# A change to a kernel

A Trainium2 kernel in raw Bass. Each change is traced through the code before it is run; then its result is given, and at the end why.

## The inputs

From the reference program:

~~~python
kernel_name = 'mk_gnn_resnorm_d2_gnn_r8_8d16bc'
~~~

The reference program's inputs, by name, type and shape:

~~~text
x: float32 [6250, 256]
src: int32 [100000]
dst: int32 [100000]
edge_type_8: int32 [100000]
L0_gnn_W1l: float32 [256, 256]
L0_gnn_b1l: float32 [256]
L0_gnn_W1r: float32 [256, 256]
L0_gnn_W2l: float32 [256, 256]
L0_gnn_b2l: float32 [256]
L0_gnn_W2r: float32 [256, 256]
L1_gnn_weight: float32 [8, 256, 256]
L1_gnn_gamma: float32 [256]
L1_gnn_beta: float32 [256]
~~~

## The kernel

This version passes the check below. Parts that the changes do not touch are left out, as marked.

~~~python
import numpy as np
import concourse.bass as bass
from concourse import mybir
from contextlib import ExitStack
P = 128
N_NODES = 6250
D = 256
N_EDGES = 100000
RELS = 8
EPS = 1e-5
BLOCKS = -(-N_NODES // P)
LAST_ROWS = N_NODES - (BLOCKS - 1) * P
WHOLE_TILES = N_EDGES // P
LAST_EDGES = N_EDGES - WHOLE_TILES * P
QUAD = 4
RUN = 4
G_SLOTS = QUAD * RUN
RUNS = -(-N_EDGES // (P * G_SLOTS))
QUADS = RUNS * RUN
TILES = QUADS * QUAD
VISITS = QUADS + BLOCKS - 1
CHUNKS = -(-TILES // P)
BOUNDS = BLOCKS + 1
KC = D // P
GROUP = 7
GROUPS = BLOCKS // GROUP
FAR = 1 << 16
SAGE = 3
VT = VISITS * QUAD
HALF = VT // 2
HALF_RELS = RELS // 2
SOURCE_LOTS = ((0, 4), (4, CHUNKS))
assert GROUPS * GROUP == BLOCKS and RUNS % 2 == 1 and HALF <= 512 and QUADS * QUAD * P > N_EDGES
def build_gnn(nc, x, src, dst, rel, W1l, b1l, W1r, W2l, b2l, W2r, Wrel, gamma, beta, out):
    fp32, bf16, i32 = mybir.dt.float32, mybir.dt.bfloat16, mybir.dt.int32
    ALU = mybir.AluOpType
    ACT = mybir.ActivationFunctionType
    ds = bass.ds
    tables = [x] + [nc.dram_tensor(f"node_table_{n}", [BLOCKS * P, D], fp32) for n in range(1, SAGE)]
    rel_table = nc.dram_tensor("node_relation_table", [BLOCKS * P * RELS, D], fp32)
    ctx = ExitStack()
    with ctx:
        def sb(name, shape, dt):
            return ctx.enter_context(nc.sbuf_tensor(name, shape, dt))
        def sem(name):
            return ctx.enter_context(nc.semaphore(name))
        X = sb("X", [P, BLOCKS, D], fp32)
        H = sb("H", [P, BLOCKS, D], fp32)
        G = sb("G", [P, G_SLOTS, D], fp32)
        M = sb("M", [P, 2, QUAD, P], fp32)
        rel_dst = sb("rel_dst", [P, VT], fp32)
        node_idx = sb("node_idx", [P, CHUNKS * P], i32)
        rel_idx = sb("rel_idx", [P, CHUNKS * P], i32)
        run_idx = sb("run_idx", [P, 2, G_SLOTS], i32)
        stage = sb("stage", [P, 2, RELS * D], fp32)
        ident = sb("ident", [P, P], fp32)
        ones = sb("ones", [P, P], fp32)
        zrow = sb("zrow", [1, 2 * D], bf16)
        node_iota = sb("node_iota", [P, P], bf16)
        eps = sb("eps", [P, 1], fp32)
        ones_col = sb("ones_col", [P, 1], fp32)
        bounds = sb("bounds", [1, BOUNDS], i32)
        rdeg = sb("rdeg", [P, BLOCKS], fp32)
        mean = sb("mean", [P, D], fp32)
        h_now = sb("h_now", [P, D], fp32)
        x1_now = sb("x1_now", [P, D], fp32)
        turned = sb("turned", [P, 2 * KC, P], fp32)
        x1T = sb("x1T", [P, KC, P], fp32)
        wT = [sb(f"wT{n}", [P, KC, D], fp32) for n in range(4)]
        biases = sb("biases", [1, 2, D], fp32)
# ... lines 71 to 79 left out
        def scratch(n, dt=fp32):
            at, taken[0] = taken[0], taken[0] + n
            return flat[:, at:at + n].bitcast(dt) if dt != fp32 else flat[:, at:at + n]
        EC = CHUNKS * P
# ... lines 84 to 101 left out
        banks = ctx.enter_context(nc.psum_tensor("banks", [P, 8, 512], fp32))
        AGG, TURN, LIN, REL = 0, 2, 3, 4
        pads = sem("pads")
        xpad = sem("xpad")
        made = sem("made")
# ... lines 107 to 120 left out
        node_idx_ready = sem("node_idx_ready")
        rel_idx_ready = sem("rel_idx_ready")
# ... lines 123 to 131 left out
        weights_turned = sem("weights_turned")
        weights_ready = sem("weights_ready")
        g_in = [sem(f"g_in{k}") for k in range(RUN)]
        run_copied = sem("run_copied")
        quad_free = sem("quad_free")
        m_ready = sem("m_ready")
        m_free = sem("m_free")
        agg_done = sem("agg_done")
        deg_clamped = sem("deg_clamped")
        deg_ready = sem("deg_ready")
        agg_read = sem("agg_read")
        turn_done = sem("turn_done")
        turn_read = sem("turn_read")
        lin_done = sem("lin_done")
        lin_read = sem("lin_read")
        table_out = sem("table_out")
        y_stats = sem("y_stats")
        y_moments = sem("y_moments")
        y_root = sem("y_root")
# ... lines 151 to 154 left out
        x1T_ready = sem("x1T_ready")
        rel_done = sem("rel_done")
        low_taken = sem("low_taken")
        high_taken = sem("high_taken")
        rel_out = [sem("rel_out0"), sem("rel_out1")]
# ... lines 160 to 177 left out
        def wait_apart(eng, semaphore, value):
            if not isinstance(value, int):
                value = eng.to_reg(value)
            eng.wait_ge(made, 1)
            eng.wait_ge(semaphore, value)
        def over_blocks(eng, steps, peel=1):
            deep = max(lag for lag, _ in steps)
            first = deep + peel
            last = first + (BLOCKS - first) // 2 * 2
            def blocks(i, parity, known):
                for lag, step in steps:
                    if not known or 0 <= i - lag < BLOCKS:
                        step(i - lag, (parity - lag) & 1)
            for i in range(first):
                blocks(i, i & 1, True)
            with eng.Fori(first, last - 1, 2) as i:
                blocks(i, first & 1, False)
                blocks(i + 1, (first + 1) & 1, False)
            for i in range(last, BLOCKS + deep):
                blocks(i, i & 1, True)
        def is_first(j):
            return isinstance(j, int) and j == 0
        def ahead(j, k):
            return min(j + k, BLOCKS) if isinstance(j, int) else j + k
        block = ctx.enter_context(nc.Block())
        @block.sync
        def _(sp):
            whole = (CHUNKS - 1) * P * P
            tail = WHOLE_TILES - (CHUNKS - 1) * P
            def load(eng, arr, to, loaded):
                to3 = to.rearrange("p (c e) -> p c e", e=P)
                eng.dma_start(to3[:, 0:CHUNKS - 1, :],
                              arr[0:whole].rearrange("(c t e) -> t c e", t=P, e=P)).then_inc(loaded, 16)
                eng.dma_start(to3[0:tail, CHUNKS - 1, :],
                              arr[whole:whole + tail * P].rearrange("(t e) -> t e", e=P)).then_inc(loaded, 16)
                eng.dma_start(to3[tail:tail + 1, CHUNKS - 1, 0:LAST_EDGES],
                              arr[whole + tail * P:N_EDGES].rearrange("(t e) -> t e", t=1)).then_inc(loaded, 16)
# ... lines 215 to 219 left out
            for g in range(GROUPS):
                b0, nb = g * GROUP, GROUP - (g == GROUPS - 1)
                sp.dma_start(X[:, b0:b0 + nb, :], x[b0 * P:(b0 + nb) * P, :].rearrange(
                    "(b p) d -> p b d", p=P)).then_inc(x_in[g], 16)
            sp.dma_start(X[0:LAST_ROWS, BLOCKS - 1, :], x[(BLOCKS - 1) * P:N_NODES, :]).then_inc(x_in[GROUPS - 1], 16)
            for w, to in zip((W1l, W1r, W2l, W2r), w_in):
                sp.dma_start(to, w.rearrange("(o p) i -> p o i", p=P)).then_inc(weights_in, 16)
            for k in range(KC):
                sp.dma_start(wrel[:, k, :].rearrange("p (r o) -> p r o", r=RELS),
                             Wrel[:, k * P:(k + 1) * P, :].rearrange("r p o -> p r o")).then_inc(consts_in, 16)
            sp.dma_start(biases[0:1, 0, :], b1l.rearrange("(a d) -> a d", a=1)).then_inc(consts_in, 16)
            sp.dma_start(biases[0:1, 1, :], b2l.rearrange("(a d) -> a d", a=1)).then_inc(consts_in, 16)
            for to, v in ((gamma_b, gamma), (beta_b, beta)):
                sp.dma_start(to, v.rearrange("(a d) -> a d", a=1).to_broadcast([P, D])).then_inc(norm_in, 16)
            for n in range(SAGE):
                before = n * BLOCKS
                def write_h(j, parity):
                    sp.wait_ge(lin_read, j + (before + 1))
                    sp.dma_start(tables[n + 1][ds(j * P, P), :], H[:, j, :]).then_inc(table_out, 16)
                def write_relations(j, parity):
                    sp.wait_ge(low_taken, j + 1)
                    sp.wait_ge(high_taken, j + 1)
                    sp.dma_start(rel_table[ds(j * P * RELS, P * RELS), :].rearrange("(p r) c -> p (r c)", r=RELS),
                                 stage[:, parity, :]).then_inc(rel_out[parity], 16)
                over_blocks(sp, [(0, write_h if n < SAGE - 1 else write_relations)])
            for g in range(GROUPS):
                b0, nb = g * GROUP, GROUP - (g == GROUPS - 1)
                sp.wait_ge(normed, GROUP * (g + 1))
                sp.dma_start(out[b0 * P:(b0 + nb) * P, :].rearrange("(b p) d -> p b d", p=P),
                             H[:, b0:b0 + nb, :]).then_inc(out_done[g % 2], 16)
            sp.dma_start(out[(BLOCKS - 1) * P:N_NODES, :], H[0:LAST_ROWS, BLOCKS - 1, :]).then_inc(out_done[1], 16)
            sp.wait_ge(out_done[0], 16 * ((GROUPS + 1) // 2))
            sp.wait_ge(out_done[1], 16 * (GROUPS // 2 + 1))
        @block.gpsimd
        def _(pool):
            gp = nc.gpsimd
            for to, v in ((dst_i, FAR), (src_i, 0), (typ_i, 0)):
                gp.memset(to[:, (CHUNKS - 1) * P:], v).then_inc(pads, 1)
            gp.memset(X[:, BLOCKS - 1, :], 0.0).then_inc(xpad, 1)
            gp.memset(ident[:, :], 0.0).then_inc(made, 1)
            gp.memset(ones[:, :], 1.0).then_inc(made, 1)
            pool.wait_ge(made, 1)
            gp.affine_select(out=ident[:, :], in_=ident[:, :], compare_op=ALU.not_equal, fill=1.0, base=0,
                             pattern=[[-1, P]], channel_multiplier=1).then_inc(made, 1)
            def count(to, width, step, base, by_partition):
                gp.iota(to, pattern=[[step, width]], base=base, channel_multiplier=by_partition,
                        allow_small_or_imprecise_dtypes=True).then_inc(made, 1)
            count(thresholds, 64, P, 0, 0)
            gp.iota(visit_iota.rearrange("p (w i) -> p w i", i=QUAD), pattern=[[1, VISITS], [0, QUAD]], base=0,
                    channel_multiplier=0, allow_small_or_imprecise_dtypes=True).then_inc(made, 1)
            count(column_iota, VT, 1, 0, 0)
            count(tile_iota, CHUNKS, P, -QUAD, 1)
            gp.iota(fourth_i, pattern=[[0, 1]], base=0, channel_multiplier=1).then_inc(made, 1)
            count(part_iota, 1, 1, 0, 1)
            count(node_iota[:, :], P, 1, -P, 0)
            gp.memset(minus_block, -float(P)).then_inc(made, 1)
            gp.memset(zrow[:, :], 0.0).then_inc(made, 1)
            gp.memset(ones_col[:, :], 1.0).then_inc(made, 1)
            gp.memset(eps[:, :], EPS).then_inc(made, 1)
            pool.wait_ge(node_idx_ready, len(SOURCE_LOTS))
            for n in range(SAGE + 1):
                idx = node_idx if n < SAGE else rel_idx
                table = tables[n] if n < SAGE else rel_table
                copies = n * RUNS
                freed = n * (QUADS - 1)
                if 0 < n < SAGE:
                    pool.wait_ge(table_out, 16 * BLOCKS * n)
                elif n == SAGE:
                    pool.wait_ge(rel_idx_ready, len(SOURCE_LOTS))
                    for parity in range(2):
                        pool.wait_ge(rel_out[parity], 16 * ((BLOCKS + 1 - parity) // 2))
                def gathers(run, parity, first=False, last=False):
                    pool.wait_ge(run_copied, run + (copies + 1))
                    for s in range(G_SLOTS):
                        k = s // QUAD
                        if s % QUAD == 0 and not first:
                            wait_apart(pool, quad_free, run * RUN + (freed + k + 1 - RUN))
                        if s == G_SLOTS - QUAD and not last:
                            gp.tensor_copy(run_idx[:, 1 - parity, :],
                                           idx[:, ds((run + 1) * G_SLOTS, G_SLOTS)]).then_inc(run_copied, 1)
                        gp.indirect_dma_start(
                            out=G[:, s, :], out_offset=None, in_=table[:, :],
                            in_offset=bass.IndirectOffsetOnAxis(ap=run_idx[:, parity, s:s + 1], axis=0),
                        ).then_inc(g_in[k], 16)
                gp.tensor_copy(run_idx[:, 0, :], idx[:, 0:G_SLOTS]).then_inc(run_copied, 1)
                gathers(0, 0, first=True)
                gathers(1, 1)
                with pool.Fori(2, RUNS - 1, 2) as run:
                    gathers(run, 0)
                    gathers(run + 1, 1)
                gathers(RUNS - 1, 0, last=True)
            pool.wait_ge(scale_ready, 1)
            for g in range(GROUPS):
                part = H[:, g * GROUP:(g + 1) * GROUP, :]
                gp.tensor_tensor(part, part, scale_b.unsqueeze(1).to_broadcast([P, GROUP, D]),
                                 ALU.mult).then_inc(scaled, 1)
        @block.tensor
        def _(pe):
            te = nc.tensor
            pe.wait_ge(made, 14)
            def turn_sources(arr, ready, turned_):
                pe.wait_ge(ready, 1)
                for k, (c0, c1) in enumerate(SOURCE_LOTS):
                    for c in range(c0, c1):
                        last = te.transpose(banks[:, REL + k, (c - c0) * P:(c - c0 + 1) * P],
                                            arr[:, c * P:(c + 1) * P], ident[:, :])
                    last.then_inc(turned_, 1)
# ... lines 327 to 354 left out
            for n in range(4):
                for k in range(KC):
                    for o in range(KC):
                        last = te.transpose(banks[:, REL + n, (k * KC + o) * P:(k * KC + o + 1) * P],
                                            w_in[n][:, o, k * P:(k + 1) * P], ident[:, :])
                last.then_inc(weights_turned, 1)
            pe.wait_ge(weights_ready, 4)
            pe.wait_ge(consts_in, 16 * 4)
# ... lines 363 to 365 left out
            for n in range(SAGE + 1):
# ... lines 367 to 369 left out
                def visit(run, k, b, parity):
                    pe.wait_ge(m_ready, run * RUN + b + (k + n * VISITS + 1))
                    pe.wait_ge(g_in[k], run * (16 * QUAD) + 16 * QUAD * (n * RUNS + 1))
                    for i in range(QUAD):
                        sel = M[:, (k + parity + n * VISITS) % 2, i, :]
                        if n == 0:
                            te.matmul(banks[:, REL + parity, 0:1], sel, ones_col[:, :],
                                      start=False, stop=False, skip_group_check=True)
                        last = te.matmul(banks[:, AGG + (parity + before) % 2, 0:D], sel, G[:, k * QUAD + i, :],
                                         start=False, stop=False, skip_group_check=True)
                        if i == 0:
                            last.then_inc(m_free, 1)
                    return last
                def visits(b, parity):
                    if n > 0 or not isinstance(b, int) or b >= 2:
                        pe.wait_ge(agg_read, b + (before - 1))
                    for bank, width in [(AGG + (parity + before) % 2, D)] + [(REL + parity, 1)] * (n == 0):
                        te.matmul(banks[:, bank, 0:width], zrow[0:1, 0:P], zrow[0:1, 0:width],
                                  start=True, stop=False, skip_group_check=True)
                    lo = te.value_load(bounds[0:1, ds(b, 1)], min_val=0, max_val=QUADS - 1)
                    hi = te.value_load(bounds[0:1, ds(b + 1, 1)], min_val=0, max_val=QUADS - 1)
                    with pe.Fori(lo >> 2, (hi >> 2) + 1) as run:
                        for k in range(RUN):
                            quad = run * RUN + k
                            with te.If((quad - lo) * (hi - 1 - quad) >= 0):
                                visit(run, k, b, parity).then_inc(quad_free, 1)
                            with te.If(quad == hi):
                                visit(run, k, b, parity).then_inc(agg_done, 1)
                def turn(j, parity):
                    pe.wait_ge(agg_read, j + (before + 1))
                    if n == SAGE - 1 and (not isinstance(j, int) or j > 1):
                        pe.wait_ge(x1T_ready, j - 1)
                    if n > 0 or not isinstance(j, int) or j > 0:
                        pe.wait_ge(turn_read, j + before)
                    for k in range(KC):
                        te.transpose(banks[:, TURN, k * P:(k + 1) * P], mean[:, k * P:(k + 1) * P], ident[:, :])
                    for k in range(KC):
                        last = te.transpose(banks[:, TURN, (KC + k) * P:(KC + k + 1) * P],
                                            h_now[:, k * P:(k + 1) * P], ident[:, :])
                    last.then_inc(turn_done, 1)
                def linear(j, parity):
                    pe.wait_ge(turn_read, j + (before + 1))
                    if n > 0 or not isinstance(j, int) or j > 0:
                        pe.wait_ge(lin_read, j + before)
                    te.matmul(banks[:, LIN, 0:D], ones[0:1, :], bias, start=True, stop=False)
                    for k in range(2 * KC):
                        last = te.matmul(banks[:, LIN, 0:D], turned[:, k, :], (wl, wr)[k // KC][:, k % KC, :],
                                         start=False, stop=(k == 2 * KC - 1))
                    last.then_inc(lin_done, 1)
                def turn_x1(j, parity):
                    pe.wait_ge(x1_ready, j + 1)
                    pe.wait_ge(turn_read, ahead(j, 2) + before)
                    for k in range(KC):
                        last = te.transpose(banks[:, TURN, k * P:(k + 1) * P], x1_now[:, k * P:(k + 1) * P],
                                            ident[:, :])
                    last.then_inc(x1_turned, 1)
                def relations(j, parity):
                    pe.wait_ge(x1T_ready, j + 1)
                    for q in range(4):
                        if q % 2 == 0 and not is_first(j):
                            pe.wait_ge((low_taken, high_taken)[q // 2], j)
                        for k in range(KC):
                            last = te.matmul(banks[:, REL + q, :], x1T[:, k, :], wrel[:, k, q * 512:(q + 1) * 512],
                                             start=(k == 0), stop=(k == KC - 1))
                        if q % 2 == 1:
                            last.then_inc(rel_done, 1)
                def sum_first(j, parity):
                    if isinstance(j, int) and j == 0:
                        pe.wait_ge(first_copied, 1)
                        te.matmul(banks[:, TURN, 0:D], ones[:, :], mean[:, :], start=True,
                                  stop=True).then_inc(first_summed, 1)
                def sums(j, parity):
                    rows = LAST_ROWS if isinstance(j, int) and j == BLOCKS - 1 else P
                    pe.wait_ge(agg_read, j + (before + 1))
                    pe.wait_ge(sq_ready, j + 1)
                    te.matmul(banks[:, LIN, 0:D], ones[0:rows, :], H[0:rows, j, :],
                              start=False, stop=False, skip_group_check=True)
                    te.matmul(banks[:, LIN, D:2 * D], ones[0:rows, :], square[0:rows, parity, :],
                              start=False, stop=False, skip_group_check=True).then_inc(sums_done, 1)
                if n < SAGE - 1:
                    over_blocks(pe, [(0, visits), (1, turn), (1, linear)])
                elif n == SAGE - 1:
                    over_blocks(pe, [(0, visits), (1, turn), (3, relations), (1, linear), (2, turn_x1)])
                else:
                    pe.wait_ge(lin_read, SAGE * BLOCKS)
                    te.matmul(banks[:, LIN, 0:2 * D], zrow[0:1, 0:P], zrow[0:1, :],
                              start=True, stop=False, skip_group_check=True)
                    over_blocks(pe, [(0, visits), (1, sum_first), (2, sums)])
        @block.vector
        def _(dve):
            ve = nc.vector
            def take_sources(turned_, idx, ready):
                for k, (c0, c1) in enumerate(SOURCE_LOTS):
                    dve.wait_ge(turned_, k + 1)
                    ve.tensor_copy(idx[:, c0 * P:c1 * P], banks[:, REL + k, 0:(c1 - c0) * P]).then_inc(ready, 1)
            dve.wait_ge(src_in, 16 * 3)
            ve.tensor_copy(src_f, src_i).then_inc(src_ready, 1)
# ... lines 467 to 505 left out
            for n in range(SAGE + 1):
                before = n * BLOCKS
                def selections(b, parity):
                    lo = ve.value_load(bounds[0:1, ds(b, 1)], min_val=0, max_val=QUADS - 1)
                    hi = ve.value_load(bounds[0:1, ds(b + 1, 1)], min_val=0, max_val=QUADS - 1)
                    with dve.Fori(lo, hi + 1) as quad:
                        dve.wait_ge(m_free, quad + b + (n * VISITS + 1))
                        ve.tensor_tensor(
                            M[:, (quad + b + n * VISITS) & 1, :, :],
                            node_iota[:, :].unsqueeze(1).to_broadcast([P, QUAD, P]),
                            rel_dst[:, ds((quad + b) * QUAD, QUAD)].unsqueeze(2).to_broadcast([P, QUAD, P]),
                            ALU.is_equal).then_inc(m_ready, 1)
                def degrees(j, parity):
                    dve.wait_ge(agg_done, j + 1)
                    ve.tensor_scalar(rdeg[:, ds(j, 1)], banks[:, REL + parity, 0:1], 1.0, None,
                                     ALU.max).then_inc(deg_clamped, 1)
                    wait_apart(dve, deg_clamped, j + 1)
                    ve.reciprocal(rdeg[:, ds(j, 1)], rdeg[:, ds(j, 1)]).then_inc(deg_ready, 1)
                def layernorm(j, parity):
                    dve.wait_ge(lin_done, j + (before + 1))
                    if not isinstance(j, int) or j > 0:
                        dve.wait_ge(x1_turned, j)
                        dve.wait_ge(x1_kept, j)
                    ve.tensor_tensor(x1_now[:, :], banks[:, LIN, 0:D], X[:, j, :], ALU.add).then_inc(lin_read, 1)
                    dve.wait_ge(lin_read, j + (before + 1))
                    ve.bn_stats(stats[:, 0, :], x1_now[:, :]).then_inc(y_stats, 1)
                    wait_apart(dve, y_stats, j + 1)
                    ve.bn_aggr(moments[:, 0, :], stats[:, 0, :]).then_inc(y_moments, 1)
                    dve.wait_ge(y_root, j + 1)
                    ve.reciprocal(rstd[:, 0:1], rstd[:, 0:1]).then_inc(y_rstd, 1)
                    dve.wait_ge(y_rstd, j + 1)
                    ve.tensor_scalar(x1_now[:, :], x1_now[:, :], moments[:, 0, 0:1], rstd[:, 0:1], ALU.subtract,
                                     ALU.mult).then_inc(x1_ready, 1)
                def take_high(j, parity):
                    if not isinstance(j, int) or j >= 2:
                        dve.wait_ge(rel_out[parity], (j - parity) * 8)
                    dve.wait_ge(rel_done, j * 2 + 2)
                    ve.tensor_copy(stage[:, parity, HALF_RELS * D:].rearrange("p (q c) -> p q c", q=2),
                                   banks[:, REL + 2:REL + 4, :]).then_inc(high_taken, 1)
                def deviations(j, parity):
                    bank = AGG + (parity + before) % 2
                    dve.wait_ge(agg_done, j + (before + 1))
                    if isinstance(j, int) and j == 0:
                        ve.tensor_copy(mean[:, :], banks[:, bank, 0:D]).then_inc(first_copied, 1)
                        dve.wait_ge(first_summed, 1)
                        ve.tensor_scalar(shift, banks[:, TURN, 0:D], 1.0 / P, None, ALU.mult).then_inc(shift_ready, 1)
                        dve.wait_ge(shift_ready, 1)
                    ve.tensor_tensor(H[:, j, :], banks[:, bank, 0:D], shift, ALU.subtract).then_inc(agg_read, 1)
                if n == 0:
                    over_blocks(dve, [(0, selections), (1, degrees)])
                elif n < SAGE - 1:
                    over_blocks(dve, [(0, selections)])
                elif n == SAGE - 1:
                    over_blocks(dve, [(0, selections), (2, layernorm), (3, take_high)])
                else:
                    over_blocks(dve, [(0, selections), (1, deviations)])
            steps = [0]
            def then(ins):
                steps[0] += 1
                ins.then_inc(bn_step, 1)
                dve.wait_ge(bn_step, steps[0])
# ... lines 567 to 600 left out
        def _(act):
# ... lines 602 to 608 left out
            for n in range(SAGE + 1):
                before = n * BLOCKS
                def means(j, parity):
                    act.wait_ge(agg_done, j + (before + 1))
                    if n == 0:
                        act.wait_ge(deg_ready, j + 1)
                    if n > 0 or not isinstance(j, int) or j > 0:
                        act.wait_ge(turn_done, j + before)
                    sc.activation(h_now[:, :], (X if n == 0 else H)[:, j, :], ACT.Copy)
                    sc.activation(mean[:, :], banks[:, AGG + (parity + before) % 2, 0:D], ACT.Copy,
                                  scale=rdeg[:, ds(j, 1)]).then_inc(agg_read, 1)
                def take_turned(j, parity):
                    act.wait_ge(turn_done, j + (before + 1))
                    if n > 0 or not isinstance(j, int) or j > 0:
                        act.wait_ge(lin_done, j + before)
                    sc.activation(turned[:, :, :], banks[:, TURN, :].rearrange("p (k m) -> p k m", m=P),
                                  ACT.Copy).then_inc(turn_read, 1)
                def hidden(j, parity):
                    wait_apart(act, lin_done, j + (before + 1))
                    sc.activation(H[:, j, :], banks[:, LIN, 0:D], ACT.Relu).then_inc(lin_read, 1)
                def root(j, parity):
                    act.wait_ge(y_moments, j + 1)
                    if not isinstance(j, int) or j > 0:
                        act.wait_ge(x1_ready, j)
                    sc.activation(rstd[:, 0:1], moments[:, 0, 1:2], ACT.Sqrt, bias=eps[:, :]).then_inc(y_root, 1)
                def keep_x1(j, parity):
                    act.wait_ge(x1_ready, j + 1)
                    sc.activation(X[:, j, :], x1_now[:, :], ACT.Copy).then_inc(x1_kept, 1)
                def take_x1T(j, parity):
                    act.wait_ge(x1_turned, j + 1)
                    if not isinstance(j, int) or j > 0:
                        act.wait_ge(rel_done, j)
                    sc.activation(x1T[:, :, :], banks[:, TURN, 0:D].rearrange("p (k m) -> p k m", m=P),
                                  ACT.Copy).then_inc(x1T_ready, 1)
                def take_low(j, parity):
                    if not isinstance(j, int) or j >= 2:
                        act.wait_ge(rel_out[parity], (j - parity) * 8)
                    act.wait_ge(rel_done, j * 2 + 1)
                    sc.activation(stage[:, parity, 0:HALF_RELS * D].rearrange("p (q c) -> p q c", q=2),
                                  banks[:, REL:REL + 2, :], ACT.Copy).then_inc(low_taken, 1)
                def squares(j, parity):
                    act.wait_ge(agg_read, j + (before + 1))
                    if not isinstance(j, int) or j >= 2:
                        act.wait_ge(sums_done, j - 1)
                    sc.activation(square[:, parity, :], H[:, j, :], ACT.Square).then_inc(sq_ready, 1)
                if n < SAGE - 1:
                    over_blocks(act, [(1, means), (1, take_turned), (1, hidden)])
                elif n == SAGE - 1:
                    over_blocks(act, [(1, means), (1, take_turned), (2, root), (2, keep_x1), (3, take_low),
                                      (2, take_x1T)])
                else:
                    over_blocks(act, [(2, squares)], peel=2)
            act.wait_ge(bn_step, 3)
            sc.activation(scale_b, scale_b, ACT.Sqrt, bias=eps[:, :]).then_inc(bn_root, 1)
            for g in range(GROUPS):
                act.wait_ge(z_moments, (g + 1) * GROUP)
                sc.activation(rstd[:, :], moments[:, :, 1], ACT.Sqrt, bias=eps[:, :]).then_inc(z_root, 1)
                act.wait_ge(norm_ready, g + 1)
                for i in range(GROUP):
                    zb = H[:, g * GROUP + i, :]
                    sc.activation(zb, zb, ACT.Identity, scale=rstd[:, i:i + 1],
                                  bias=nbias[:, i:i + 1]).then_inc(normed, 1)
_INS = ['x', 'src', 'dst', 'edge_type_8', 'L0_gnn_W1l', 'L0_gnn_b1l', 'L0_gnn_W1r', 'L0_gnn_W2l', 'L0_gnn_b2l',
        'L0_gnn_W2r', 'L1_gnn_weight', 'L1_gnn_gamma', 'L1_gnn_beta']
_OUT = ((N_NODES, D), 'float32')
def kernel(**inputs):
    import concourse.bacc as _bacc
    from concourse.bass_utils import run_bass_kernel_spmd as _run
    nc = _bacc.Bacc("TRN2", target_bir_lowering=False, num_devices=1)
    arrays, args = {}, []
    for name in _INS:
        a = np.ascontiguousarray(inputs[name])
        arrays[f"in_{name}"] = a
        args.append(nc.dram_tensor(f"in_{name}", a.shape, mybir.dt.from_np(a.dtype), kind="ExternalInput").ap())
    args.append(nc.dram_tensor("result", _OUT[0], mybir.dt.from_np(np.dtype(_OUT[1])), kind="ExternalOutput").ap())
    build_gnn(nc, *args)
    return _run(nc, [arrays], core_ids=[0]).results[0]["result"]
~~~

## The check

Each version is built for the chip and then run in the instruction-level simulator with its race detector on. The run must end, and the outputs must be finite and agree with the reference within bounds. A version can fail by a data race, a semaphore race, a deadlock, NaN or inf, wrong values, a read of memory that it has not written, or a refusal by the build. The simulator fills memory that was never written with NaN and refuses most reads of bytes that still belong to an earlier tile. The race detector takes semaphore waits and drains, with what follows from them, as order. Queue order serves between TensorE's matmuls and transposes, except in the row-tile case below; on another engine it does not order a compute instruction's write after an earlier compute instruction's read, whatever the distance. It also counts as data races, when nothing orders them, two engines on one PSUM bank and 32-partition quadrant, reads included; two matmuls from different row tiles of one tiling mode into one bank and quadrant; and two Pool instructions in which different Q7 cores both read or both write the same 16 partitions, the cores being counted from each operand's start partition. A wait on an engine's compute instruction covers its earlier compute instructions. Most reads of SBUF or PSUM bytes last written under another tensor's name are refused, padding included.

## Change 1, to the kernel above

~~~diff
--- before.py
+++ after.py
@@ -26,6 +26,7 @@
 GROUPS = BLOCKS // GROUP
 FAR = 1 << 16
 SAGE = 3
+G_WIDTH = D + 16
 VT = VISITS * QUAD
 HALF = VT // 2
 HALF_RELS = RELS // 2
@@ -46,7 +47,7 @@
             return ctx.enter_context(nc.semaphore(name))
         X = sb("X", [P, BLOCKS, D], fp32)
         H = sb("H", [P, BLOCKS, D], fp32)
-        G = sb("G", [P, G_SLOTS, D], fp32)
+        G = sb("G", [P, G_SLOTS, G_WIDTH], fp32)
         M = sb("M", [P, 2, QUAD, P], fp32)
         rel_dst = sb("rel_dst", [P, VT], fp32)
         node_idx = sb("node_idx", [P, CHUNKS * P], i32)
@@ -58,12 +59,13 @@
         zrow = sb("zrow", [1, 2 * D], bf16)
         node_iota = sb("node_iota", [P, P], bf16)
         eps = sb("eps", [P, 1], fp32)
-        ones_col = sb("ones_col", [P, 1], fp32)
         bounds = sb("bounds", [1, BOUNDS], i32)
         rdeg = sb("rdeg", [P, BLOCKS], fp32)
         mean = sb("mean", [P, D], fp32)
         h_now = sb("h_now", [P, D], fp32)
         x1_now = sb("x1_now", [P, D], fp32)
+        h_next = sb("h_next", [P, D], fp32)
+        hT = sb("hT", [P, KC, P], fp32)
         turned = sb("turned", [P, 2 * KC, P], fp32)
         x1T = sb("x1T", [P, KC, P], fp32)
         wT = [sb(f"wT{n}", [P, KC, D], fp32) for n in range(4)]
@@ -132,7 +134,7 @@
         weights_turned = sem("weights_turned")
         weights_ready = sem("weights_ready")
         g_in = [sem(f"g_in{k}") for k in range(RUN)]
-        run_copied = sem("run_copied")
+        run_copied = [sem("run_copied0"), sem("run_copied1")]
         quad_free = sem("quad_free")
         m_ready = sem("m_ready")
         m_free = sem("m_free")
@@ -144,7 +146,12 @@
         turn_read = sem("turn_read")
         lin_done = sem("lin_done")
         lin_read = sem("lin_read")
-        table_out = sem("table_out")
+        hT_done = sem("hT_done")
+        hT_ready = sem("hT_ready")
+        projected = sem("projected")
+        left_taken = sem("left_taken")
+        root_kept = sem("root_kept")
+        table_out = [sem("table_out0"), sem("table_out1")]
         y_stats = sem("y_stats")
         y_moments = sem("y_moments")
         y_root = sem("y_root")
@@ -231,17 +238,26 @@
             sp.dma_start(biases[0:1, 1, :], b2l.rearrange("(a d) -> a d", a=1)).then_inc(consts_in, 16)
             for to, v in ((gamma_b, gamma), (beta_b, beta)):
                 sp.dma_start(to, v.rearrange("(a d) -> a d", a=1).to_broadcast([P, D])).then_inc(norm_in, 16)
-            for n in range(SAGE):
-                before = n * BLOCKS
-                def write_h(j, parity):
-                    sp.wait_ge(lin_read, j + (before + 1))
-                    sp.dma_start(tables[n + 1][ds(j * P, P), :], H[:, j, :]).then_inc(table_out, 16)
-                def write_relations(j, parity):
-                    sp.wait_ge(low_taken, j + 1)
-                    sp.wait_ge(high_taken, j + 1)
-                    sp.dma_start(rel_table[ds(j * P * RELS, P * RELS), :].rearrange("(p r) c -> p (r c)", r=RELS),
-                                 stage[:, parity, :]).then_inc(rel_out[parity], 16)
-                over_blocks(sp, [(0, write_h if n < SAGE - 1 else write_relations)])
+            for n in range(SAGE + 1):
+                idx = node_idx if n < SAGE else rel_idx
+                ready = node_idx_ready if n < SAGE else rel_idx_ready
+                def copy_run(run, half):
+                    for k in range(RUN):
+                        sp.wait_ge(g_in[k], run * (16 * QUAD) + 16 * QUAD * (n * RUNS - 1))
+                    sp.dma_start(run_idx[:, half, :], idx[:, ds(run * G_SLOTS, G_SLOTS)]
+                                 ).then_inc(run_copied[half], 16)
+                sp.wait_ge(ready, len(SOURCE_LOTS))
+                for run in range(2):
+                    if n > 0:
+                        for k in range(RUN):
+                            sp.wait_ge(g_in[k], 16 * QUAD * (n * RUNS - 1 + run))
+                    half = (run + n) % 2
+                    sp.dma_start(run_idx[:, half, :], idx[:, run * G_SLOTS:(run + 1) * G_SLOTS]
+                                 ).then_inc(run_copied[half], 16)
+                with sp.Fori(2, RUNS - 2, 2) as run:
+                    copy_run(run, n % 2)
+                    copy_run(run + 1, (1 + n) % 2)
+                copy_run(RUNS - 1, n % 2)
             for g in range(GROUPS):
                 b0, nb = g * GROUP, GROUP - (g == GROUPS - 1)
                 sp.wait_ge(normed, GROUP * (g + 1))
@@ -274,40 +290,37 @@
             count(node_iota[:, :], P, 1, -P, 0)
             gp.memset(minus_block, -float(P)).then_inc(made, 1)
             gp.memset(zrow[:, :], 0.0).then_inc(made, 1)
-            gp.memset(ones_col[:, :], 1.0).then_inc(made, 1)
+            gp.memset(G[:, :, D:D + 1], 1.0).then_inc(made, 1)
             gp.memset(eps[:, :], EPS).then_inc(made, 1)
             pool.wait_ge(node_idx_ready, len(SOURCE_LOTS))
             for n in range(SAGE + 1):
                 idx = node_idx if n < SAGE else rel_idx
                 table = tables[n] if n < SAGE else rel_table
-                copies = n * RUNS
                 freed = n * (QUADS - 1)
                 if 0 < n < SAGE:
-                    pool.wait_ge(table_out, 16 * BLOCKS * n)
+                    for parity in range(2):
+                        pool.wait_ge(table_out[parity], 16 * n * ((BLOCKS + 1 - parity) // 2))
                 elif n == SAGE:
-                    pool.wait_ge(rel_idx_ready, len(SOURCE_LOTS))
                     for parity in range(2):
                         pool.wait_ge(rel_out[parity], 16 * ((BLOCKS + 1 - parity) // 2))
-                def gathers(run, parity, first=False, last=False):
-                    pool.wait_ge(run_copied, run + (copies + 1))
+                def gathers(run, parity, first=False):
                     for s in range(G_SLOTS):
                         k = s // QUAD
+                        if s == 0:
+                            half = (parity + n) % 2
+                            wait_apart(pool, run_copied[half], run * 8 + 8 * (n * RUNS - half + 2))
                         if s % QUAD == 0 and not first:
                             wait_apart(pool, quad_free, run * RUN + (freed + k + 1 - RUN))
-                        if s == G_SLOTS - QUAD and not last:
-                            gp.tensor_copy(run_idx[:, 1 - parity, :],
-                                           idx[:, ds((run + 1) * G_SLOTS, G_SLOTS)]).then_inc(run_copied, 1)
                         gp.indirect_dma_start(
-                            out=G[:, s, :], out_offset=None, in_=table[:, :],
-                            in_offset=bass.IndirectOffsetOnAxis(ap=run_idx[:, parity, s:s + 1], axis=0),
+                            out=G[:, s, 0:D], out_offset=None, in_=table[:, :],
+                            in_offset=bass.IndirectOffsetOnAxis(ap=run_idx[:, half, s:s + 1], axis=0),
                         ).then_inc(g_in[k], 16)
-                gp.tensor_copy(run_idx[:, 0, :], idx[:, 0:G_SLOTS]).then_inc(run_copied, 1)
                 gathers(0, 0, first=True)
                 gathers(1, 1)
-                with pool.Fori(2, RUNS - 1, 2) as run:
+                with pool.Fori(2, RUNS - 2, 2) as run:
                     gathers(run, 0)
                     gathers(run + 1, 1)
-                gathers(RUNS - 1, 0, last=True)
+                gathers(RUNS - 1, 0)
             pool.wait_ge(scale_ready, 1)
             for g in range(GROUPS):
                 part = H[:, g * GROUP:(g + 1) * GROUP, :]
@@ -370,12 +383,10 @@
                 def visit(run, k, b, parity):
                     pe.wait_ge(m_ready, run * RUN + b + (k + n * VISITS + 1))
                     pe.wait_ge(g_in[k], run * (16 * QUAD) + 16 * QUAD * (n * RUNS + 1))
+                    width = D + (n == 0)
                     for i in range(QUAD):
-                        sel = M[:, (k + parity + n * VISITS) % 2, i, :]
-                        if n == 0:
-                            te.matmul(banks[:, REL + parity, 0:1], sel, ones_col[:, :],
-                                      start=False, stop=False, skip_group_check=True)
-                        last = te.matmul(banks[:, AGG + (parity + before) % 2, 0:D], sel, G[:, k * QUAD + i, :],
+                        last = te.matmul(banks[:, AGG + (parity + before) % 2, 0:width],
+                                         M[:, (k + parity + n * VISITS) % 2, i, :], G[:, k * QUAD + i, 0:width],
                                          start=False, stop=False, skip_group_check=True)
                         if i == 0:
                             last.then_inc(m_free, 1)
@@ -383,9 +394,8 @@
                 def visits(b, parity):
                     if n > 0 or not isinstance(b, int) or b >= 2:
                         pe.wait_ge(agg_read, b + (before - 1))
-                    for bank, width in [(AGG + (parity + before) % 2, D)] + [(REL + parity, 1)] * (n == 0):
-                        te.matmul(banks[:, bank, 0:width], zrow[0:1, 0:P], zrow[0:1, 0:width],
-                                  start=True, stop=False, skip_group_check=True)
+                    te.matmul(banks[:, AGG + (parity + before) % 2, 0:D + (n == 0)], zrow[0:1, 0:P],
+                              zrow[0:1, 0:D + (n == 0)], start=True, stop=False, skip_group_check=True)
                     lo = te.value_load(bounds[0:1, ds(b, 1)], min_val=0, max_val=QUADS - 1)
                     hi = te.value_load(bounds[0:1, ds(b + 1, 1)], min_val=0, max_val=QUADS - 1)
                     with pe.Fori(lo >> 2, (hi >> 2) + 1) as run:
@@ -397,8 +407,6 @@
                                 visit(run, k, b, parity).then_inc(agg_done, 1)
                 def turn(j, parity):
                     pe.wait_ge(agg_read, j + (before + 1))
-                    if n == SAGE - 1 and (not isinstance(j, int) or j > 1):
-                        pe.wait_ge(x1T_ready, j - 1)
                     if n > 0 or not isinstance(j, int) or j > 0:
                         pe.wait_ge(turn_read, j + before)
                     for k in range(KC):
@@ -416,9 +424,32 @@
                         last = te.matmul(banks[:, LIN, 0:D], turned[:, k, :], (wl, wr)[k // KC][:, k % KC, :],
                                          start=False, stop=(k == 2 * KC - 1))
                     last.then_inc(lin_done, 1)
+                def turn_h(j, parity):
+                    pe.wait_ge(lin_read, j + (before + 1))
+                    if not is_first(j):
+                        pe.wait_ge(hT_ready, j)
+                    for k in range(KC):
+                        last = te.transpose(banks[:, REL, k * P:(k + 1) * P], h_next[:, k * P:(k + 1) * P], ident[:, :])
+                    last.then_inc(hT_done, 1)
+                def project(j, parity):
+                    pe.wait_ge(hT_ready, j + 1)
+                    if not is_first(j):
+                        pe.wait_ge(left_taken, j)
+                        pe.wait_ge(root_kept, j)
+                    for k in range(KC):
+                        te.matmul(banks[:, REL + 1, 0:D], hT[:, k, :], wT[2][:, k, :],
+                                  start=(k == 0), stop=(k == KC - 1))
+                    te.matmul(banks[:, REL + 2, 0:D], ones[0:1, :], biases[0:1, 1, :], start=True, stop=False)
+                    for k in range(KC):
+                        last = te.matmul(banks[:, REL + 2, 0:D], hT[:, k, :], wT[3][:, k, :],
+                                         start=False, stop=(k == KC - 1))
+                    last.then_inc(projected, 1)
                 def turn_x1(j, parity):
                     pe.wait_ge(x1_ready, j + 1)
-                    pe.wait_ge(turn_read, ahead(j, 2) + before)
+                    if is_first(j):
+                        pe.wait_ge(turn_read, (SAGE - 1) * BLOCKS)
+                    else:
+                        pe.wait_ge(x1T_ready, j)
                     for k in range(KC):
                         last = te.transpose(banks[:, TURN, k * P:(k + 1) * P], x1_now[:, k * P:(k + 1) * P],
                                             ident[:, :])
@@ -446,12 +477,14 @@
                               start=False, stop=False, skip_group_check=True)
                     te.matmul(banks[:, LIN, D:2 * D], ones[0:rows, :], square[0:rows, parity, :],
                               start=False, stop=False, skip_group_check=True).then_inc(sums_done, 1)
-                if n < SAGE - 1:
+                if n == 0:
                     over_blocks(pe, [(0, visits), (1, turn), (1, linear)])
-                elif n == SAGE - 1:
-                    over_blocks(pe, [(0, visits), (1, turn), (3, relations), (1, linear), (2, turn_x1)])
+                elif n == 1:
+                    over_blocks(pe, [(0, visits), (2, turn_h), (1, turn), (2, project), (1, linear)])
+                elif n == 2:
+                    over_blocks(pe, [(0, visits), (2, relations), (1, turn_x1)])
                 else:
-                    pe.wait_ge(lin_read, SAGE * BLOCKS)
+                    pe.wait_ge(lin_read, (SAGE - 1) * BLOCKS)
                     te.matmul(banks[:, LIN, 0:2 * D], zrow[0:1, 0:P], zrow[0:1, :],
                               start=True, stop=False, skip_group_check=True)
                     over_blocks(pe, [(0, visits), (1, sum_first), (2, sums)])
@@ -517,17 +550,22 @@
                             ALU.is_equal).then_inc(m_ready, 1)
                 def degrees(j, parity):
                     dve.wait_ge(agg_done, j + 1)
-                    ve.tensor_scalar(rdeg[:, ds(j, 1)], banks[:, REL + parity, 0:1], 1.0, None,
+                    ve.tensor_scalar(rdeg[:, ds(j, 1)], banks[:, AGG + parity, D:D + 1], 1.0, None,
                                      ALU.max).then_inc(deg_clamped, 1)
                     wait_apart(dve, deg_clamped, j + 1)
                     ve.reciprocal(rdeg[:, ds(j, 1)], rdeg[:, ds(j, 1)]).then_inc(deg_ready, 1)
+                def keep_root(j, parity):
+                    dve.wait_ge(projected, j + 1)
+                    ve.tensor_tensor(H[:, j, :], banks[:, REL + 2, 0:D], X[:, j, :], ALU.add).then_inc(root_kept, 1)
                 def layernorm(j, parity):
-                    dve.wait_ge(lin_done, j + (before + 1))
+                    dve.wait_ge(agg_done, j + (before + 1))
                     if not isinstance(j, int) or j > 0:
                         dve.wait_ge(x1_turned, j)
                         dve.wait_ge(x1_kept, j)
-                    ve.tensor_tensor(x1_now[:, :], banks[:, LIN, 0:D], X[:, j, :], ALU.add).then_inc(lin_read, 1)
-                    dve.wait_ge(lin_read, j + (before + 1))
+                    ve.scalar_tensor_tensor(out=x1_now[:, :], in0=banks[:, AGG + (parity + before) % 2, 0:D],
+                                            scalar=rdeg[:, ds(j, 1)], in1=H[:, j, :], op0=ALU.mult,
+                                            op1=ALU.add).then_inc(agg_read, 1)
+                    dve.wait_ge(agg_read, j + (before + 1))
                     ve.bn_stats(stats[:, 0, :], x1_now[:, :]).then_inc(y_stats, 1)
                     wait_apart(dve, y_stats, j + 1)
                     ve.bn_aggr(moments[:, 0, :], stats[:, 0, :]).then_inc(y_moments, 1)
@@ -553,10 +591,10 @@
                     ve.tensor_tensor(H[:, j, :], banks[:, bank, 0:D], shift, ALU.subtract).then_inc(agg_read, 1)
                 if n == 0:
                     over_blocks(dve, [(0, selections), (1, degrees)])
-                elif n < SAGE - 1:
-                    over_blocks(dve, [(0, selections)])
-                elif n == SAGE - 1:
-                    over_blocks(dve, [(0, selections), (2, layernorm), (3, take_high)])
+                elif n == 1:
+                    over_blocks(dve, [(0, selections), (2, keep_root)])
+                elif n == 2:
+                    over_blocks(dve, [(0, selections), (1, layernorm), (2, take_high)])
                 else:
                     over_blocks(dve, [(0, selections), (1, deviations)])
             steps = [0]
@@ -625,7 +663,36 @@
                                   ACT.Copy).then_inc(turn_read, 1)
                 def hidden(j, parity):
                     wait_apart(act, lin_done, j + (before + 1))
-                    sc.activation(H[:, j, :], banks[:, LIN, 0:D], ACT.Relu).then_inc(lin_read, 1)
+                    if n == 0:
+                        sc.activation(H[:, j, :], banks[:, LIN, 0:D], ACT.Relu).then_inc(lin_read, 1)
+                    else:
+                        if not is_first(j):
+                            act.wait_ge(hT_done, j)
+                        sc.activation(h_next[:, :], banks[:, LIN, 0:D], ACT.Relu).then_inc(lin_read, 1)
+                def write_h(j, parity):
+                    act.wait_ge(lin_read, j + 1)
+                    act.dma_start(tables[1][ds(j * P, P), :], H[:, j, :]).then_inc(table_out[parity], 16)
+                def take_hT(j, parity):
+                    act.wait_ge(hT_done, j + 1)
+                    if not is_first(j):
+                        act.wait_ge(projected, j)
+                    sc.activation(hT[:, :, :], banks[:, REL, 0:D].rearrange("p (k m) -> p k m", m=P),
+                                  ACT.Copy).then_inc(hT_ready, 1)
+                def take_left(j, parity):
+                    if isinstance(j, int) and j < 2:
+                        act.wait_ge(weights_turned, 4)
+                    else:
+                        act.wait_ge(table_out[parity], (j - parity) * 8 + 16 * ((BLOCKS + 1 - parity) // 2))
+                    act.wait_ge(projected, j + 1)
+                    sc.activation(stage[:, parity, 0:D], banks[:, REL + 1, 0:D], ACT.Copy).then_inc(left_taken, 1)
+                def write_left(j, parity):
+                    act.wait_ge(left_taken, j + 1)
+                    act.dma_start(tables[2][ds(j * P, P), :], stage[:, parity, 0:D]).then_inc(table_out[parity], 16)
+                def write_relations(j, parity):
+                    act.wait_ge(low_taken, j + 1)
+                    act.wait_ge(high_taken, j + 1)
+                    act.dma_start(rel_table[ds(j * P * RELS, P * RELS), :].rearrange("(p r) c -> p (r c)", r=RELS),
+                                  stage[:, parity, :]).then_inc(rel_out[parity], 16)
                 def root(j, parity):
                     act.wait_ge(y_moments, j + 1)
                     if not isinstance(j, int) or j > 0:
@@ -641,7 +708,9 @@
                     sc.activation(x1T[:, :, :], banks[:, TURN, 0:D].rearrange("p (k m) -> p k m", m=P),
                                   ACT.Copy).then_inc(x1T_ready, 1)
                 def take_low(j, parity):
-                    if not isinstance(j, int) or j >= 2:
+                    if isinstance(j, int) and j < 2:
+                        act.wait_ge(table_out[parity], 2 * 16 * ((BLOCKS + 1 - parity) // 2))
+                    else:
                         act.wait_ge(rel_out[parity], (j - parity) * 8)
                     act.wait_ge(rel_done, j * 2 + 1)
                     sc.activation(stage[:, parity, 0:HALF_RELS * D].rearrange("p (q c) -> p q c", q=2),
@@ -651,11 +720,13 @@
                     if not isinstance(j, int) or j >= 2:
                         act.wait_ge(sums_done, j - 1)
                     sc.activation(square[:, parity, :], H[:, j, :], ACT.Square).then_inc(sq_ready, 1)
-                if n < SAGE - 1:
-                    over_blocks(act, [(1, means), (1, take_turned), (1, hidden)])
-                elif n == SAGE - 1:
-                    over_blocks(act, [(1, means), (1, take_turned), (2, root), (2, keep_x1), (3, take_low),
-                                      (2, take_x1T)])
+                if n == 0:
+                    over_blocks(act, [(1, means), (2, write_h), (1, take_turned), (1, hidden)])
+                elif n == 1:
+                    over_blocks(act, [(1, means), (3, write_left), (2, take_hT), (1, take_turned), (2, take_left),
+                                      (1, hidden)])
+                elif n == 2:
+                    over_blocks(act, [(3, write_relations), (1, root), (1, keep_x1), (2, take_low), (1, take_x1T)])
                 else:
                     over_blocks(act, [(2, squares)], peel=2)
             act.wait_ge(bn_step, 3)
~~~

### Trace

1. Hunks in order.
- `G_WIDTH = D + 16` = 272. `G` grows from 256 to 272 columns.
- `ones_col` goes. `h_next` [128,256] and `hT` [128,2,128] come.
- `run_copied` becomes two semaphores. `hT_done`, `hT_ready`, `projected`, `left_taken`, `root_kept` are new, and `table_out` becomes two.
- SP: table writes leave. `run_idx` halves are filled by DMA, with waits on `g_in`.
- Pool: memset of `G` column 256; new `table_out` and `run_copied` waits; copies removed; gathers write `0:D`.
- PE: degree column rides in the AGG bank. `turn_h` (bank 4) and `project` (banks 5, 6) are new; pass 2 loses `turn` and `linear`.
- DVE: `degrees` reads AGG. `keep_root` is new, and `layernorm` reads AGG, `rdeg` and `H`.
- ACT: `hidden` splits; `write_h`, `take_hT`, `take_left`, `write_left` and `write_relations` are placed; the order lists change.

2. Constants: BLOCKS 49, RUNS 49, QUADS 196, VISITS 244. Does `Fori(2, RUNS - 2, 2)` lose a trip? The range 2..46 under bound 47 has 23 trips, the same as under 48. With `run + 1` it reaches 47, and run 48 follows statically.

3. `run_idx` halves. Global run g = 49n + run, half g % 2. The Pool waits for `run * 8 + 8 * (n * RUNS - half + 2)` = 8(g - half + 2). g=0 gives 16; g=1 gives 16; g=2 gives 32; g=48 gives 400; g=49 (n=1, run 0, half 1) gives 8(48+2)=400, the 25th copy of half 1. All match.
Can two copies to one half be in flight? The copy for g waits `g_in[k]` >= 64(g-1) for every k, so all gathers through g-2 have landed. Those gathers needed copy g-2. At n=1, run 0: 64·48, covering g=47, half 1. Run 1: 64·49. Closed.

4. Can a newer gather fill the `g_in` count? The quad k of run r is issued only after `quad_free` shows quad k of run r-1 consumed, and that visit waited for its full count. The first run of a pass has no `quad_free` wait, but it follows all `table_out` or `rel_out`, whose writers follow the last `agg_done`. The Trainium skill's DMA page warns about two in-flight DMAs sharing a semaphore; here each group's full count precedes the next group. The index read is likewise behind a DMA completion wait.

5. `made`: ident, ones, select, thresholds, visit, column, tile, fourth, part, node, minus_block, zrow, G, eps make 14. `pe.wait_ge(made, 14)` therefore covers G's ones. The gathers touch only `G[:, s, 0:D]`, so column 256 keeps its 1.0. Whether the scratch `flat` lies over `G` is in left-out lines and cannot be settled here.

6. Degree column. Width 257 fp32 is 1028 bytes, under a 2 KiB bank. The zero matmul spans 257 columns of `zrow` (512 wide), with start=True. Do DVE and ACT now read one AGG bank together? `degrees` reads it, waits `deg_clamped`, then increments `deg_ready`. `means` has `act.wait_ge(deg_ready, j + 1)`, so the reads are ordered. PE reuses the bank for j+2 after `agg_read` j, later than both.

7. Table counts. Parity 0 has 25 blocks, parity 1 has 24. Pool waits 400/384 at n=1, 800/768 at n=2. `take_left` at j=2: 16+400=416, block 0's left write. j=47: 46·8+384=752 = 384+23·16, blocks 1..45. Only one write per stage half is unresolved at such a wait. `take_low` at j<2 waits 800 or 768, so stage is free of left writes. `take_high` writes columns 1024 onward, which left writes do not read.
With ACT deep=3, i runs 0..3 static, so j=0 and j=1 of lag 2 are ints, as the branches need.

8. Pass 1 progress at trip i=10. PE: visits 10, turn_h 8, turn 9, project 8, linear 9. ACT: means 9, write_left 7, take_hT 8, take_turned 9, take_left 8, hidden 9. DVE: selections 10, keep_root 8.
turn_h 8 needs hidden 8, from ACT's trip 9, whose waits are all on PE's trip 9. turn 9 needs means 9, first in ACT's trip. project 8 needs take_hT 8, which needs turn_h 8 and project 7. linear 9 needs take_turned 9, placed before take_left 8. No cycle appears. At the end, i=49,50 on PE drain block 48 and i=51 on ACT writes it.

9. Pass 1 memory. `h_next` is rewritten after `hT_done` j; `hT` after `projected` j. Bank 4 is rewritten after `hT_ready` j; bank 5 after `left_taken`, bank 6 after `root_kept`. Their setup use is behind `weights_ready` 4. `keep_root` overwrites H[:, j] after `projected`, itself after `means` read it. Pass 0's DMA read of H was completed before pass 1 gathers, hence before `agg_done`. `hT` is feature-major, like `turned`; wT[2] and wT[3] are W2l and W2r. The selection of `wl, wr, bias` is left out.

10. Pass 2 arithmetic: AGG of hW2l times `rdeg`, plus H = hW2r + b2 + X. By linearity this equals the mean projected. The `scalar_tensor_tensor` has one PSUM tensor, one SBUF tensor and a [128,1] scalar, all from partition 0; legal. `x1_now` is then waited on through `agg_read`.
H[:, 48] has no direct `root_kept` 49 wait. Is it ordered? Pass 2's `m_ready` comes from later DVE instructions, PE waits on it, and `agg_done` returns it to DVE. That covers the earlier `keep_root`.

11. Pass 2 progress, i=10: PE visits 10, relations 8, turn_x1 9. DVE selections 10, layernorm 9, take_high 8. ACT write_relations 7, root 9, keep_x1 9, take_low 8, take_x1T 9.
layernorm 9 needs root 9, preceded only by write_relations 7, whose inputs are from trip 9. relations 8 needs take_x1T 8 from ACT's trip 9. turn_x1 9 needs layernorm 9, after visits 10. No cycle; `agg_read` for visits 10 needs layernorm 8 in DVE's trip 9.
`take_x1T` waits only `rel_done` j, where each block adds 2. Is x1T overwritten early? turn_x1 j is queued after relations j-1, and `x1_turned` j+1 covers it.

12. Boundaries. turn_x1 0 waits `turn_read` 98, the exact total of passes 0 and 1. relations 0 waits x1T, which follows take_left 48 and take_hT 48 on ACT and keep_root 48 on DVE. Visits at n=2, b=0 wait 97: block 47 of pass 1, same bank. Pass 3 clears LIN after `lin_read` 98, also the exact total. `rel_idx_ready` is waited by SP before it copies pass 3 indices.

13. Space: +1024 for G, +2048 for the new buffers, about 3 KiB; printed buffers sum to 170,576 bytes before the omitted ones, so the full total cannot be formed.

14. No fault was followed to a failure. The riskiest new access is DVE's read of the AGG degree column beside ACT's read of that bank, closed by `act.wait_ge(deg_ready, j + 1)`. Next is the SP refill of `run_idx`, closed by the four `g_in` waits. Residual doubt lies in left-out aliasing and total space. The forecast is a pass.

Verdict before the run: it passes the check (chance of passing: 83 in 100).

### Result

The version passed the check.

## Why change 1 passed

A near version failed with a semaphore race:

~~~text
SemaphoreRace: SP (I-104) increments semaphore 140:run_copied from 32 to 48 and is not ordered after Pool (I-391)'s wait for it >= 32, which can be met by SP (I-84) (incremented it to 32) and also by this update: on hardware the wait may pass after either.
~~~

From that version to this one (the hunks that bear on the fault; 3 others are left out):

~~~diff
--- before.py
+++ after.py
@@ -308,10 +308,11 @@
                         k = s // QUAD
                         if s == 0:
-                            wait_apart(pool, run_copied, run * 16 + 16 * (n * RUNS + 1))
+                            half = (parity + n) % 2
+                            wait_apart(pool, run_copied[half], run * 8 + 8 * (n * RUNS - half + 2))
                         if s % QUAD == 0 and not first:
                             wait_apart(pool, quad_free, run * RUN + (freed + k + 1 - RUN))
                         gp.indirect_dma_start(
                             out=G[:, s, 0:D], out_offset=None, in_=table[:, :],
-                            in_offset=bass.IndirectOffsetOnAxis(ap=run_idx[:, (parity + n) % 2, s:s + 1], axis=0),
+                            in_offset=bass.IndirectOffsetOnAxis(ap=run_idx[:, half, s:s + 1], axis=0),
                         ).then_inc(g_in[k], 16)
                 gathers(0, 0, first=True)
~~~

The easiest place to break was the handover of `run_idx` from SP to Pool. `copy_run` waits until `g_in[k]` reaches 64(g-1), with g the run counted over all passes. That shows the gathers through g-2 have landed, so Pool has passed its wait for copy g-2. It shows nothing about Pool's wait for copy g-1, nor that copy g-1 has landed.

With one semaphore, the third copy (g=2) can therefore start while the second has still to land and Pool has still to pass its wait for it. The near version's message says this: SP's increment from 32 to 48 is not ordered after Pool's wait for >= 32.

Here each half has its own count: `.then_inc(run_copied[half], 16)` and Pool's `run * 8 + 8 * (n * RUNS - half + 2)`. The previous increment on that semaphore belongs to copy g-2, whose wait the `g_in` count already covers. Pool's targets are 16, 16, 32 for g=0, 1, 2 and 400 for g=49, the 25th copy into half 1.

The rule comes from the message. The Trainium skill's DMA page gives the chip's reason: two DMAs in flight on one semaphore can meet a threshold before the earlier one has landed. `table_out` and `rel_out` are split by parity in the same way.

The trace in hindsight. Step 3 decided it: "gathers through g-2 have landed. Those gathers needed copy g-2" is the order that makes one semaphore per half safe, though the step framed it as a question about the buffer half.

Step 8 is false in "whose waits are all on PE's trip 9". In that ACT trip, `means` 8 waits on `agg_done` from visits 8, in PE's trip 8, and `take_left` also waits on `table_out`. The absence of a cycle stands.

Other recounted figures hold: 14 `made` increments, 752, 98 and 170,576 bytes. Steps 5, 9 and 13 left open scratch aliasing, the choice of `wl, wr, bias` and the total space; the pass settles these for the build and the simulator. A run on the chip: not run.

To carry over. When a double buffer's refill moves to DMA, check that each increment of a completion semaphore is ordered after the consumer's wait for the increment before it, or after that earlier increment itself. If the free signal reaches back only two fills, as `g_in` does here, and the refill does not wait for the previous copy to land, each half needs its own semaphore.
